# A change to a kernel

A Trainium2 kernel in raw Bass. Each change is traced through the code before it is run; then its result is given, and at the end why.

## The inputs

From the reference program:

~~~python
kernel_name = 'mk_gnn_preln_d2_gnn_r8_8da96c'
~~~

The reference program's inputs, by name, type and shape:

~~~text
x: float32 [1250, 512]
src: int32 [21250]
dst: int32 [21250]
edge_attr_20: float32 [21250, 20]
edge_attr_3: float32 [21250, 3]
edge_weight: float32 [21250]
L0_gnn_W_in2f_s: float32 [128, 128]
L0_gnn_W_in2f_v: float32 [128, 128]
L0_gnn_Wf1: float32 [20, 128]
L0_gnn_bf1: float32 [128]
L0_gnn_Wf2: float32 [128, 768]
L0_gnn_bf2: float32 [768]
L0_gnn_W1_s: float32 [256, 128]
L0_gnn_W1_v: float32 [256, 128]
L0_gnn_W2_s: float32 [128, 128]
L0_gnn_W2_v: float32 [128, 128]
L1_gnn_W1: float32 [128, 512]
L1_gnn_b1: float32 [128]
L1_gnn_W2: float32 [64, 128]
L1_gnn_b2: float32 [64]
L1_gnn_Wd1: float32 [128, 64]
L1_gnn_bd1: float32 [128]
L1_gnn_Wd2: float32 [256, 128]
L1_gnn_bd2: float32 [256]
L1_gnn_Wd3: float32 [512, 256]
L1_gnn_bd3: float32 [512]
~~~

## The kernel

This version passes the check below. Parts that the changes do not touch are left out, as marked.

~~~python
from contextlib import ExitStack
import numpy as np
import concourse.bass as bass
import concourse.mybir as mybir
F32 = mybir.dt.float32
BF16 = mybir.dt.bfloat16
F16 = mybir.dt.float16
I32 = mybir.dt.int32
U32 = mybir.dt.uint32
F32R = mybir.dt.float32r
ALU = mybir.AluOpType
ACT = mybir.ActivationFunctionType
AX_X = mybir.AxisListType.X
P = 128
N = 1250
NB = (N + P - 1) // P
NPAD = NB * P
LAST = N - (NB - 1) * P
E = 21250
EP, EC = 125, 170
SW = 64
SB = NPAD // SW
HALF = NPAD // 2
GT = 3
GROUPS = 62
NT = GROUPS * GT
assert NT >= (E + SB * (P - 1)) // P and GROUPS % 2 == 0
NTX = NT + 3 * GT
D = 512
C = 128
RBF = 20
RW = 32
CO, SRCL, KEYS, KEYD, DST = 20, 24, 25, 26, 27
NOBODY = 2000.0
Y0 = float(1.0 / np.sqrt(4.0 * np.pi))
Y1 = float(np.sqrt(3.0 / (4.0 * np.pi)))
EPS = 1e-5
UPPER = -(1 << 12)
UN = 2 * GT
TW = NTX + NTX % 2
BC = 10
BATCHES = EC // BC
assert BATCHES % 2 == 1 and EC % BC == 0
def gnn_kernel(nc, a, out):
    ctx = ExitStack()
    with ctx:
        def sem(name):
            return ctx.enter_context(nc.semaphore(name))
        def keep(name, shape, dt):
            return ctx.enter_context(nc.sbuf_tensor(name, shape, dt))
        rec_dram = nc.dram_tensor("rec_dram", [E + 1, RW], F32).ap()
        node_dram = nc.dram_tensor("node_dram", [NPAD, D], F32).ap()
        AGG = keep("AGG", [P, SB, D], F32)
        AT = keep("AT", [P, SB, HALF], F32)
        X = keep("X", [P, NB, D], F32)
        EIDX = keep("EIDX", [P, NTX], U32)
        FLUSH = keep("FLUSH", [1, NT // UN], I32)
        BLOCK = keep("BLOCK", [1, NT + 1], I32)
# ... lines 59 to 87 left out
def spread(ap, axis, n):
    shape = list(ap.shape)
    shape[axis] = n
    return ap.broadcast_to(shape)
class Chain:
    def __init__(self, engine, semaphore):
        self.engine, self.semaphore, self.count = engine, semaphore, 0
    def link(self, instruction):
        self.count += 1
        instruction.then_inc(self.semaphore, 1)
        self.engine.wait_ge(self.semaphore, self.count)
def prologue(nc, a, k):
    AGG, AT, X, EIDX, FLUSH = k["AGG"], k["AT"], k["X"], k["EIDX"], k["FLUSH"]
# ... lines 101 to 103 left out
    with ExitStack() as ctx:
        def sb(name, shape, dt):
            return ctx.enter_context(nc.sbuf_tensor("sort_" + name, shape, dt))
        def ps(name, shape, dt=F32):
            return ctx.enter_context(nc.psum_tensor("sort_" + name, shape, dt))
        def sem(name):
            return ctx.enter_context(nc.semaphore("sort_" + name))
        REC = sb("REC", [EP, EC, RW], F32)
# ... lines 112 to 124 left out
        MASK = maskflat.rearrange("p (b c) -> p b c", b=SB)
        scanflat = AGG[:, :, :].rearrange("p b d -> p (b d)")[0:EP, 0:SB * EC]
        SCAN = scanflat.rearrange("p (b c) -> p b c", b=SB)
# ... lines 128 to 164 left out
        H = spare[:, 0:2 * D].rearrange("p (i d) -> p i d", i=2)
        HT = spare[:, 2 * D:4 * D].rearrange("p (i c n) -> p i c n", i=2, c=4)
        GS = spare[:, 4 * D:6 * D].rearrange("p (i d) -> p i d", i=2)
# ... lines 168 to 219 left out
        def _(sp):
            sp.dma_start(srci[:, :], a["src"].rearrange("(p c) -> p c", p=EP)).then_inc(s_edges, 16)
            sp.dma_start(dsti[:, :], a["dst"].rearrange("(p c) -> p c", p=EP)).then_inc(s_edges, 16)
            sp.dma_start(dirs[:, :, :], a["edge_attr_3"].rearrange("(p c) i -> p c i", p=EP)).then_inc(s_dirs, 16)
            sp.dma_start(rcut[:, :], a["edge_weight"].rearrange("(p c) -> p c", p=EP)).then_inc(s_dirs, 16)
            sp.wait_ge(s_xzero, 1)
            sp.dma_start(X[:, 0:NB - 1, :],
                         a["x"][0:(NB - 1) * P, :].rearrange("(b p) d -> p b d", p=P)).then_inc(s_x, 16)
            sp.dma_start(X[0:LAST, NB - 1, :], a["x"][(NB - 1) * P:N, :]).then_inc(s_x, 16)
            for i, name in enumerate(("W_in2f_s", "W_in2f_v")):
                sp.dma_start(win[:, i, :], a["L0_gnn_" + name]).then_inc(s_raw, 16)
            sp.dma_start(w1raw[:, :], a["L1_gnn_W1"]).then_inc(s_raw, 16)
            sp.dma_start(w2raw[:, :], a["L1_gnn_W2"]).then_inc(s_raw, 16)
            for i in range(2):
                sp.dma_start(wd1raw[:, i, :], a["L1_gnn_Wd1"]).then_inc(s_raw, 16)
            sp.dma_start(wd2raw[:, :, :], a["L1_gnn_Wd2"].rearrange("(j p) n -> p j n", p=P)).then_inc(s_raw, 16)
            sp.dma_start(wd3raw[:, :, :], a["L1_gnn_Wd3"].rearrange("(j p) n -> p j n", p=P)).then_inc(s_raw, 16)
            sp.dma_start(wf2raw, a["L0_gnn_Wf2"][:, 0:D]).then_inc(s_raw, 16)
            for i in range(3):
                sp.dma_start(bf2r[i:i + 1, :], a["L0_gnn_bf2"][0:D].rearrange("(o n) -> o n", o=1)).then_inc(s_raw, 16)
            for b in range(NB):
                sp.wait_ge(s_gc, b + 1)
                sp.dma_start(node_dram[b * P:(b + 1) * P, :], GS[:, b % 2, :]).then_inc(s_gout[b % 2], 16)
            sp.wait_ge(s_rec, 1)
            sp.dma_start(rec_dram[1:E + 1, :].rearrange("(p c) w -> p c w", p=EP), REC[:, :, :]).then_inc(s_recs, 16)
            sp.dma_start(rec_dram[0:1, :], rec0[:, :]).then_inc(s_recs, 16)
            for i in range(2):
                sp.wait_ge(s_gout[i], 16 * (NB // 2))
            sp.wait_ge(s_recs, 32)
        @block.scalar
        def _(act):
# ... lines 251 to 275 left out
            def normalise(b):
                if b >= 2:
                    act.wait_ge(s_ht, b - 1)
                act.activation(H[:, b % 2, :], X[:, b, :], ACT.Relu, bias=shift[:, b:b + 1],
                               scale=rstd[:, b:b + 1]).then_inc(s_h, 1)
            def turned(b):
                act.wait_ge(s_ht, b + 1)
                if b >= 2:
                    act.wait_ge(s_g, b - 1)
                act.copy(HT[:, b % 2, :, :].rearrange("p c n -> p (c n)"), psT[:, b % 2, :]).then_inc(s_htc, 1)
            normalise(0)
            normalise(1)
# ... lines 288 to 297 left out
            for n, dst in enumerate((k["w1T"][:, :, :].rearrange("p c n -> p (c n)"), None,
                                     k["wd3T"][:, 0, :], k["wd3T"][:, 1, :])):
                act.wait_ge(s_wt, n + 1)
                if dst is not None:
                    act.copy(dst, psW[:, :]).then_inc(s_wtc, 1)
                else:
                    act.copy(k["w2T"][:, :], psW[:, 0:SW])
                    act.copy(k["wd1T"][:, :], psW[:, P:2 * P])
                    act.copy(k["wd2T"][:, :], psW[:, 2 * P:4 * P]).then_inc(s_wtc, 1)
            def scale_lanes(n, r):
                act.wait_ge(s_lane, n + 1)
                act.activation(lpart[:, r, :, :], lhot[:, r, :, :], ACT.Copy, scale=partno[0:EP, :]).then_inc(s_part, 1)
# ... lines 310 to 315 left out
        def _(pool):
            chain = Chain(pool, p_chain)
            pool.memset(X[:, NB - 1, :], 0.0).then_inc(s_xzero, 1)
            pool.memset(wf1[:, :, :], 0.0).then_inc(s_xzero, 1)
            pool.memset(k["epsc"][:, :], EPS)
            pool.memset(k["halfc"][:, :], 0.5)
            pool.memset(zeros[:, :], 0.0)
            pool.memset(ones3[:, :], 1.0)
            pool.memset(REC[:, :, DST + 1:RW], 0.0)
            chain.link(pool.memset(rec0[:, :], 0.0))
            chain.link(pool.memset(rec0[:, SRCL:KEYD + 1], NOBODY))
            pool.iota(iotab[:, :], [[1, SB]], base=0, channel_multiplier=0, allow_small_or_imprecise_dtypes=True)
            pool.iota(colno[:, :], [[1, EC]], base=1, channel_multiplier=0, allow_small_or_imprecise_dtypes=True)
            pool.iota(partno[:, :], [[0, 1]], base=0, channel_multiplier=1, allow_small_or_imprecise_dtypes=True)
            pool.iota(tcol[:, :], [[1, NT + 1]], base=0, channel_multiplier=0, allow_small_or_imprecise_dtypes=True)
            pool.iota(k["iota64"][:, :], [[1, SW]], base=0, channel_multiplier=0, allow_small_or_imprecise_dtypes=True)
            pool.iota(k["iotah"][:, :], [[1, HALF]], base=0, channel_multiplier=0, allow_small_or_imprecise_dtypes=True)
            chain.link(pool.memset(onesf[:, :], 1.0))
            chain.link(pool.affine_select(out=ident[:, :], in_=onesf[:, :], compare_op=ALU.is_equal, fill=0.0, base=0,
                                          pattern=[[-1, P]], channel_multiplier=1))
            pool.affine_select(out=upper[:, :], in_=onesf[:, :], compare_op=ALU.is_ge, fill=0.0, base=-1,
                               pattern=[[1, P]], channel_multiplier=-1).then_inc(s_const, 1)
            pool.wait_ge(s_const, 1)
            pool.sem_inc(s_iden, 1)
            pool.iota(steps[:, :, :], [[1, TW], [0, BC]], base=0, channel_multiplier=0,
                      allow_small_or_imprecise_dtypes=True).then_inc(s_steps, 1)
            pool.wait_ge(s_pos, 1)
            pool.memset(AT[:, :, :], 0.0).then_inc(p_zero, 1)
            pool.wait_ge(s_le, 1)
            for i in range(2):
                pool.wait_ge(s_gout[i], 16 * (NB // 2))
            pool.wait_ge(s_bias, 1)
            pool.memset(AGG[:, :, :], 0.0).then_inc(p_zero, 1)
            pool.wait_ge(p_zero, 2)
        @block.vector
        def _(dve):
# ... lines 352 to 356 left out
            link(dve.tensor_scalar(tmpi[:, :], srci[:, :], SW - 1, None, ALU.bitwise_and))
            dve.tensor_scalar(hi[:, :], dsti[:, :], float(HALF), None, ALU.is_ge).then_inc(v_chain, 1)
            chain.count += 1
            dve.tensor_copy(REC[:, :, SRCL], tmpi[:, :]).then_inc(v_chain, 1)
            chain.count += 1
            link(dve.tensor_copy(REC[:, :, DST].bitcast(U32), dsti[:, :]))
            dve.scalar_tensor_tensor(out=REC[:, :, KEYS], in0=hi[:, :], scalar=float(SW), in1=REC[:, :, SRCL],
                                     op0=ALU.mult, op1=ALU.add)
            dve.scalar_tensor_tensor(out=REC[:, :, KEYD], in0=hi[:, :], scalar=-float(HALF), in1=dsti[:, :],
                                     op0=ALU.mult, op1=ALU.add)
            dve.wait_ge(s_iden, 1)
# ... lines 368 to 415 left out
            link(dve.tensor_tensor(le, spread(tcol[:, :].rearrange("p (t o) -> p t o", o=1), 2, SB - 1),
                                   spread(incl[0:1, 0:SB - 1].rearrange("p (o b) -> p o b", o=1), 1, NT + 1), ALU.is_ge))
            link(dve.tensor_reduce(blkt[:, 1:NT + 2], le, AX_X, ALU.add))
            dve.sem_inc(s_le, 1)
            link(dve.tensor_scalar(blkt[:, 0:1], blkt[:, 1:2], 0.0, None, ALU.add))
            link(dve.memset(blkt[:, NT + 1:NT + 2], float(SB)))
            link(dve.tensor_tensor(neq[:, :], blkt[:, 0:NT + 1], blkt[:, 1:NT + 2], ALU.not_equal))
            for u in range(UN):
                last = dve.tensor_scalar(bits[:, :, u], neq[:, 0:NT].rearrange("p (i u) -> p i u", u=UN)[:, :, u],
                                         float(1 << u), None, ALU.mult)
            link(last)
            link(dve.tensor_reduce(mask[:, :], bits[:, :, :], AX_X, ALU.add))
            dve.tensor_copy(FLUSH[:, :], mask[:, :])
            dve.tensor_copy(k["BLOCK"][:, :], blkt[:, 0:NT + 1])
            dve.wait_ge(s_raw, 16 * 12)
            link(dve.tensor_copy(w2p.rearrange("p (k h f) -> p h f k", k=2, h=2),
# ... lines 432 to 453 left out
            def one_hots(n, r):
                dve.wait_ge(s_hotfree, n + 1)
                cols = bass.ds(BC * n, BC)
                dve.tensor_tensor(lhot[:, r, :, :], steps[0:EP, 0:P, :],
                                  spread(lane[:, cols].rearrange("p (o c) -> p o c", o=1), 1, P),
                                  ALU.is_equal).then_inc(s_lane, 1)
                dve.tensor_tensor(thot[:, r, :, :], steps[0:EP, :, :],
                                  spread(tile[:, cols].rearrange("p (o c) -> p o c", o=1), 1, TW), ALU.is_equal)
                dve.wait_ge(s_lane, n + 1)
                dve.tensor_tensor(lcol[:, r, :, :], lhot[:, r, :, :],
                                  spread(colno[0:EP, cols].rearrange("p (o c) -> p o c", o=1), 1, P),
                                  ALU.mult).then_inc(s_hot, 1)
# ... lines 466 to 473 left out
        def _(pe):
            pe.wait_ge(s_cnt, 1)
            pe.wait_ge(s_iden, 1)
            pe.matmul(psC[0:EP, 0:SB], upper[0:EP, 0:EP], cnt[:, :], start=True, stop=True)
            pe.matmul(psC[:, SB:2 * SB], onesf[0:EP, :], cnt[:, :], start=True, stop=True).then_inc(s_tot, 1)
            def transposes(b):
                pe.wait_ge(s_h, b + 1)
                if b >= 2:
                    pe.wait_ge(s_htc, b - 1)
                h = H[:, b % 2, :]
                hv = h[:, C:D].rearrange("p (c i) -> p i c", i=3)
                pe.transpose(psT[:, b % 2, 0:P], h[:, 0:C], ident[:, :])
                for i in range(3):
                    last = pe.transpose(psT[:, b % 2, P * (i + 1):P * (i + 2)], hv[:, i, :], ident[:, :])
                last.then_inc(s_ht, 1)
            pe.wait_ge(s_raw, 16 * 12)
            transposes(0)
            for b in range(NB):
                if b + 1 < NB:
                    transposes(b + 1)
                pe.wait_ge(s_htc, b + 1)
                if b >= 2:
                    pe.wait_ge(s_gc, b - 1)
                for c in range(4):
                    last = pe.matmul(psG[:, b % 2, P * c:P * (c + 1)], HT[:, b % 2, c, :], win[:, min(c, 1), :],
                                     start=True, stop=True)
                last.then_inc(s_g, 1)
            wd1v = wd1raw[:, :, :].rearrange("p i n -> p (i n)")
            jobs = [
                [(w1raw[:, P * j:P * j + P], P * j, P) for j in range(4)],
                [(w2raw[:, :], 0, SW), (wd1v, P, P), (wd2raw[:, 0, :], 2 * P, P), (wd2raw[:, 1, :], 3 * P, P)],
                [(wd3raw[:, j, 0:P], P * j, P) for j in range(4)],
                [(wd3raw[:, j, P:2 * P], P * j, P) for j in range(4)],
            ]
            for n, job in enumerate(jobs):
                if n:
                    pe.wait_ge(s_wtc, n)
                for src, at, rows in job:
                    last = pe.transpose(psW[:, at:at + rows], src, ident[0:rows, 0:rows])
                last.then_inc(s_wt, 1)
            pe.matmul(psE[:, 0:2 * TW], zeros[0:1, 0:P], zeros[0:1, 0:2 * TW], start=True, stop=False,
                      skip_group_check=True).then_inc(s_hotfree, 2)
            def place(n, r):
                pe.wait_ge(s_hot, n + 1)
                pe.wait_ge(s_part, n + 1)
                for c in range(BC):
                    pe.matmul(psE[:, 0:TW], lpart[:, r, :, c], thot[:, r, :, c], start=False, stop=False,
                              skip_group_check=True)
                    last = pe.matmul(psE[:, TW:2 * TW], lcol[:, r, :, c], thot[:, r, :, c], start=False, stop=False,
                                     skip_group_check=True)
                last.then_inc(s_hotfree, 1)
            with pe.Fori(0, BATCHES // 2) as i:
                for r in range(2):
                    place(2 * i + r, r)
            place(BATCHES - 1, 0)
            pe.matmul(psE[:, 0:2 * TW], zeros[0:1, 0:P], zeros[0:1, 0:2 * TW], start=False, stop=True,
                      skip_group_check=True).then_inc(s_perm, 1)
def edge_loop(nc, k):
    AGG, AT, EIDX, FLUSH, BLOCK = k["AGG"], k["AT"], k["EIDX"], k["FLUSH"], k["BLOCK"]
# ... lines 533 to 535 left out
    with ExitStack() as ctx:
        def sb(name, shape, dt):
            return ctx.enter_context(nc.sbuf_tensor("loop_" + name, shape, dt))
        def ps(name, shape, dt=F32):
            return ctx.enter_context(nc.psum_tensor("loop_" + name, shape, dt))
        def sem(name):
            return ctx.enter_context(nc.semaphore("loop_" + name))
# ... lines 543 to 556 left out
        khot = sb("khot", [P, 2, GT, P], BF16)
        dhot = sb("dhot", [P, 2, GT, HALF], BF16)
        along = sb("along", [P, 2, GT, C], F32)
        prod = sb("prod", [P, 2, 6, C], F32)
        zrow = sb("zrow", [1, D], BF16)
        zerof = sb("zerof", [P, D], F32)
        psW = ps("psW", [P, 2, D])
        psZ = ps("psZ", [P, D])
        psF = ps("psF", [P, D])
        psA = ps("psA", [P, D])
        psN = ps("psN", [P, 2, D])
        staged = sem("staged")
        rec_in = [sem(f"rec_in{q}") for q in range(2)]
# ... lines 570 to 582 left out
        keys_ready = sem("keys_ready")
        shot_ready = sem("shot_ready")
        along_begun = sem("along_begun")
        along_x = sem("along_x")
        along_ready = sem("along_ready")
        w_ready = sem("w_ready")
        prod_done = sem("prod_done")
        summed = sem("summed")
        copied = sem("copied")
        flushed = sem("flushed")
        counts_copied = sem("counts_copied")
        counts_flushed = sem("counts_flushed")
        zeroed = sem("zeroed")
        pool_turn = sem("pool_turn")
        block = ctx.enter_context(nc.Block())
        @block.gpsimd
        def _(pool):
            def gather_rec(q):
                for j in range(GT):
                    pool.indirect_dma_start(out=rec[:, q, j, :], out_offset=None, in_=rec_dram,
                                            in_offset=bass.IndirectOffsetOnAxis(ap=stage[:, q, j:j + 1], axis=0)
                                            ).then_inc(rec_in[q], 16)
            def gather_node(q):
                for j in range(GT):
                    pool.indirect_dma_start(out=node[:, q, j, :], out_offset=None, in_=node_dram,
                                            in_offset=bass.IndirectOffsetOnAxis(
                                                ap=rec[:, q, j, DST:DST + 1].bitcast(U32), axis=0)
                                            ).then_inc(node_in[q], 16)
            pool.wait_ge(staged, 1)
            gather_rec(0)
            pool.wait_ge(staged, 2)
            gather_rec(1)
            pool.wait_ge(rec_in[0], 16 * GT)
            gather_node(0)
            with pool.Fori(0, GROUPS // 2) as i:
                for q in range(2):
                    s = 2 * i + q
                    pool.wait_ge(rec_in[1 - q], 16 * GT * (i + 1 + q))
                    pool.wait_ge(prod_done, GT * s + 1)
                    pool.sem_inc(pool_turn, 1)
                    gather_node(1 - q)
                    pool.wait_ge(staged, s + 3)
                    pool.wait_ge(keys_ready, s + 1)
                    pool.wait_ge(shot_ready, s + 1)
                    pool.wait_ge(along_ready, s + 1)
                    pool.wait_ge(rec_turned, s + 1)
                    pool.wait_ge(node_in[q], 16 * GT * (i + 1))
                    pool.sem_inc(pool_turn, 1)
                    gather_rec(q)
            for q in range(2):
                pool.wait_ge(rec_in[q], 16 * GT * (GROUPS // 2 + 1))
            pool.wait_ge(node_in[0], 16 * GT * (GROUPS // 2 + 1))
        @block.scalar
        def _(act):
            def attributes():
                for j in range(GT):
                    rows = slice(RW * j, RW * j + RBF)
                    last = act.copy(fT[rows, :], psF[rows, 0:P])
                last.then_inc(fT_ready, 1)
            def soften(n):
                act.wait_ge(z_ready, n + 1)
                act.wait_ge(h_added, n + 1)
                act.activation(absz[:, :], psZ[:, 0:GT * P], ACT.Abs, bias=bf1c[:, 0:1]).then_inc(abs_done, 1)
                act.activation(relz[:, :], psZ[:, 0:GT * P], ACT.Relu, bias=bf1c[:, 0:1]).then_inc(z_used, 1)
                act.wait_ge(abs_done, n + 1)
                act.activation(expz[:, :], absz[:, :], ACT.Exp, scale=-1.0).then_inc(exp_done, 1)
                act.wait_ge(exp_done, n + 1)
                act.activation(logz[:, :], expz[:, :], ACT.Ln, bias=halfc[:, 0:1], scale=0.5).then_inc(soft_done, 1)
            def upper(q, n):
                act.wait_ge(h_cut, n + 1)
                act.copy(hu[:, q, :], hcut[:, :]).then_inc(hu_ready, 1)
            def factors(q, n, tiles):
                act.wait_ge(hot_ready, n + 1)
                for j in tiles:
                    for c in range(4):
                        last = act.activation(shot[:, q, j, c, :], hot[:, q, j, :], ACT.Copy,
                                              scale=rec[:, q, j, CO + c:CO + c + 1])
                if tiles[-1] == GT - 1:
                    last.then_inc(shot_ready, 1)
            def begin_along(q):
                for j in range(GT):
                    last = act.activation(along[:, q, j, :], node[:, q, j, C:2 * C], ACT.Copy,
                                          scale=rec[:, q, j, CO + 1:CO + 2])
                last.then_inc(along_begun, 1)
            def empty(t):
                b = act.value_load(BLOCK[0:1, bass.ds(t, 1)], min_val=0, max_val=SB - 1)
                act.wait_ge(summed, t + 1)
                act.copy(AT[:, bass.ds(b, 1), 0:D].rearrange("p o d -> p (o d)"), psN[:, 0, :])
                act.copy(AT[:, bass.ds(b, 1), D:HALF].rearrange("p o d -> p (o d)"),
                         psN[:, 1, 0:HALF - D]).then_inc(counts_copied, 1)
                act.wait_ge(counts_copied, t + 1)
                act.copy(psN[:, 0, :], zerof[:, :])
                act.copy(psN[:, 1, 0:HALF - D], zerof[:, 0:HALF - D]).then_inc(counts_flushed, 1)
            def flush(t, ended):
                with act.If(ended > 0):
                    empty(t)
                with act.Else():
                    act.wait_ge(summed, t + 1)
                    act.sem_inc(counts_copied, 1)
                    act.sem_inc(counts_flushed, 1)
            act.preload_act_table_set("natural_log_exp_and_others")
            act.wait_ge(zeroed, 3)
            act.wait_ge(rec_turned, 1)
            attributes()
            soften(0)
            upper(0, 0)
            act.wait_ge(node_in[0], 16 * GT)
            begin_along(0)
            factors(0, 0, (0, 1, 2))
            act.wait_ge(rec_turned, 2)
            act.wait_ge(z_ready, 1)
            attributes()
            with act.Fori(0, GROUPS // 2) as i:
                for q in range(2):
                    s = 2 * i + q
                    if q == 0:
                        ends = act.value_load(FLUSH[0:1, bass.ds(i, 1)], min_val=0, max_val=(1 << UN) - 1)
                    flush(UN * i + GT * q, (ends >> (GT * q)) & 1)
                    soften(s + 1)
                    factors(1 - q, s + 1, (0,))
                    upper(1 - q, s + 1)
                    flush(UN * i + GT * q + 1, (ends >> (GT * q + 1)) & 1)
                    factors(1 - q, s + 1, (1,))
                    act.wait_ge(node_in[1 - q], 16 * GT * (i + 1 + q))
                    begin_along(1 - q)
                    flush(UN * i + GT * q + 2, (ends >> (GT * q + 2)) & 1)
                    act.wait_ge(rec_turned, s + 3)
                    attributes()
                    factors(1 - q, s + 1, (2,))
            empty(NT)
        @block.vector
        def _(dve):
            def number(q, n):
                dve.tensor_copy(stage[:, q, :], EIDX[:, bass.ds(GT * n, GT)]).then_inc(staged, 1)
            def hots(q, n):
                dve.tensor_tensor(hot[:, q, :, :], spread(iota64[:, :].rearrange("p (o w) -> p o w", o=1), 1, GT),
                                  spread(rec[:, q, :, SRCL:SRCL + 1], 2, SW), ALU.is_equal).then_inc(hot_ready, 1)
            def keys(q):
                for j in range(GT):
                    dve.tensor_scalar(khot[:, q, j, :], iotah[:, 0:P], rec[:, q, j, KEYS:KEYS + 1], None, ALU.is_equal)
                    last = dve.tensor_scalar(dhot[:, q, j, :], iotah[:, :], rec[:, q, j, KEYD:KEYD + 1], None,
                                             ALU.is_equal)
                last.then_inc(keys_ready, 1)
            def add_hidden(n, first=False):
                dve.wait_ge(soft_done, n + 1)
                dve.wait_ge(z_used, n + 1)
                if not first:
                    dve.wait_ge(hr_ready, n)
                dve.tensor_tensor(hsum[:, :], relz[:, :], logz[:, :], ALU.add).then_inc(h_added, 1)
                dve.wait_ge(h_added, n + 2)
                if not first:
                    dve.wait_ge(hu_ready, n)
                dve.tensor_scalar(hcut[:, :].bitcast(I32), hsum[:, :].bitcast(I32), UPPER, None,
                                  ALU.bitwise_and).then_inc(h_cut, 1)
            def rest(q, n):
                dve.wait_ge(h_cut, n + 1)
                dve.tensor_tensor(hr[:, q, :], hsum[:, :], hcut[:, :], ALU.subtract).then_inc(hr_ready, 1)
            def end_along(q, n):
                dve.wait_ge(along_begun, n + 1)
                for i in (1, 2):
                    for j in range(GT):
                        if i == 2:
                            dve.wait_ge(along_x, GT * n + j + 1)
                        last = dve.scalar_tensor_tensor(out=along[:, q, j, :], in0=node[:, q, j, C * (1 + i):C * (2 + i)],
                                                        scalar=rec[:, q, j, CO + 1 + i:CO + 2 + i],
                                                        in1=along[:, q, j, :], op0=ALU.mult, op1=ALU.add)
                        if i == 1:
                            last.then_inc(along_x, 1)
                last.then_inc(along_ready, 1)
            def products(q, j, r):
                xs = spread(node[:, q, j, 0:C].rearrange("p (o f) -> p o f", o=1), 1, 2)
                dve.tensor_tensor(prod[:, r, 0:2, :], psW[:, r, 0:2 * C].rearrange("p (k f) -> p k f", k=2), xs, ALU.mult)
                dve.tensor_tensor(prod[:, r, 2, :], psW[:, r, 2 * C:3 * C], along[:, q, j, :], ALU.mult)
                xv = node[:, q, j, C:D].rearrange("p (i f) -> p i f", i=3)
                wd = spread(psW[:, r, 3 * C:4 * C].rearrange("p (o f) -> p o f", o=1), 1, 3)
                dve.tensor_tensor(prod[:, r, 3:6, :], wd, xv, ALU.mult).then_inc(prod_done, 1)
            def empty(t):
                b = dve.value_load(BLOCK[0:1, bass.ds(t, 1)], min_val=0, max_val=SB - 1)
                dve.wait_ge(summed, t + 1)
                dve.tensor_copy(AGG[:, bass.ds(b, 1), :].rearrange("p o d -> p (o d)"), psA[:, :]).then_inc(copied, 1)
                dve.wait_ge(copied, t + 1)
                dve.memset(psA[:, :], 0.0).then_inc(flushed, 1)
            def flush(t, ended):
                with dve.If(ended > 0):
                    empty(t)
                with dve.Else():
                    dve.wait_ge(summed, t + 1)
                    dve.sem_inc(copied, 1)
                    dve.sem_inc(flushed, 1)
            dve.memset(zrow[:, :], 0.0).then_inc(zeroed, 1)
            dve.memset(fT[:, :], 0.0).then_inc(zeroed, 1)
            dve.memset(zerof[:, :], 0.0).then_inc(zeroed, 1)
            number(0, 0)
            number(1, 1)
            dve.sem_inc(prod_done, 1)
            dve.sem_inc(h_added, 1)
            dve.wait_ge(rec_in[0], 16 * GT)
            number(0, 2)
# ... lines 781 to 785 left out
            with dve.Fori(0, GROUPS // 2) as i:
                for q in range(2):
                    s = 2 * i + q
                    for j in range(GT):
                        u = GT * q + j
                        t = UN * i + u
                        if u == 0:
                            ends = dve.value_load(FLUSH[0:1, bass.ds(i, 1)], min_val=0, max_val=(1 << UN) - 1)
                        if j == 0:
                            dve.wait_ge(along_ready, s + 1)
                        dve.wait_ge(w_ready, t + 1)
                        products(q, j, u % 2)
                        flush(t, (ends >> u) & 1)
                        if j == GT - 1:
                            end_along(1 - q, s + 1)
                        if j == 0:
                            dve.wait_ge(rec_in[1 - q], 16 * GT * (i + 1 + q))
                            hots(1 - q, s + 1)
                            number(1 - q, s + 3)
                        if j == 1:
                            add_hidden(s + 1)
                            rest(1 - q, s + 1)
                            keys(1 - q)
            empty(NT)
        @block.tensor
        def _(pe):
            def turn(q):
                pe.transpose(psF[0:GT * RW, 0:P], rec[:, q, :, :].rearrange("p j w -> p (j w)"),
                             ident[:, :]).then_inc(rec_turned, 1)
            def z():
                for j in range(GT):
                    last = pe.matmul(psZ[:, P * j:P * (j + 1)], wf1[:, j, :], fT[:, :], start=True, stop=True)
                last.then_inc(z_ready, 1)
            def filter_(q, j, r):
                pe.matmul(psW[:, r, :], ones3[:, :], bias3[:, :], start=True, stop=False)
                cols = slice(P * j, P * (j + 1))
                pe.matmul(psW[:, r, :], hu[:, q, cols], w2u[:, :], start=False, stop=False)
                pe.matmul(psW[:, r, :], hu[:, q, cols], w2r[:, :], start=False, stop=False)
                pe.matmul(psW[:, r, :], hr[:, q, cols], w2u[:, :], start=False, stop=True).then_inc(w_ready, 1)
            def open_sums(start, stop):
                pe.matmul(psA[:, :], zrow[:, 0:P], zrow[:, :], start=start, stop=stop, skip_group_check=True)
                pe.matmul(psN[:, 0, :], zrow[:, 0:P], zrow[:, :], start=start, stop=stop, skip_group_check=True)
                return pe.matmul(psN[:, 1, 0:HALF - D], zrow[:, 0:P], zrow[:, 0:HALF - D], start=start, stop=stop,
                                 skip_group_check=True)
            def add(dst, left, right):
                return pe.matmul(dst, left, right, start=False, stop=False, skip_group_check=True)
            def sums(q, j, r):
                def to(kind):
                    return psA[:, SW * kind:SW * (kind + 1)]
                add(to(0), prod[:, r, 0, :], shot[:, q, j, 0, :])
                add(psA[:, SW * 2:SW * 5], prod[:, r, 1, :], shot[:, q, j, 1:4, :].rearrange("p c w -> p (c w)"))
                add(to(1), prod[:, r, 2, :], hot[:, q, j, :])
                for i in range(3):
                    add(to(5 + i), prod[:, r, 3 + i, :], shot[:, q, j, 0, :])
            def counts(q, j):
                add(psN[:, 0, :], khot[:, q, j, :], dhot[:, q, j, 0:D])
                add(psN[:, 1, 0:HALF - D], khot[:, q, j, :], dhot[:, q, j, D:HALF]).then_inc(summed, 1)
            pe.wait_ge(zeroed, 2)
            open_sums(True, False).then_inc(summed, 1)
            pe.wait_ge(rec_in[0], 16 * GT)
            turn(0)
            pe.wait_ge(fT_ready, 1)
            z()
            pe.wait_ge(rec_in[1], 16 * GT)
            turn(1)
            pe.wait_ge(hu_ready, 1)
            pe.wait_ge(hr_ready, 1)
            filter_(0, 0, 0)
            with pe.Fori(0, GROUPS // 2) as i:
                for q in range(2):
                    s = 2 * i + q
                    for j in range(GT):
                        u = GT * q + j
                        t = UN * i + u
                        if j == 0:
                            pe.wait_ge(fT_ready, s + 2)
# ... lines 862 to 866 left out
                            turn(q)
                            pe.wait_ge(hu_ready, s + 2)
                            pe.wait_ge(hr_ready, s + 2)
                        pe.wait_ge(prod_done, t + 1)
                        filter_(q if j < GT - 1 else 1 - q, (j + 1) % GT, (u + 1) % 2)
                        if j == 0:
                            pe.wait_ge(keys_ready, s + 1)
                            pe.wait_ge(shot_ready, s + 1)
                        pe.wait_ge(prod_done, t + 2)
                        pe.wait_ge(flushed, t + 1)
                        sums(q, j, u % 2)
                        pe.wait_ge(counts_flushed, t + 1)
                        counts(q, j)
            pe.wait_ge(flushed, NT + 1)
            pe.wait_ge(counts_flushed, NT + 1)
            open_sums(False, True)
def epilogue(nc, out, k):
    AGG, AT, X, ident, onesf = k["AGG"], k["AT"], k["X"], k["ident"], k["onesf"]
    w1s, w1v, w2s, w2v = k["w1s"], k["w1v"], k["w2s"], k["w2v"]
    w1T, w2T, wd1T, wd2T, wd3T = k["w1T"], k["w2T"], k["wd1T"], k["wd2T"], k["wd3T"]
    b1c, b2c, bd1c, bd2c, bd3r, epsc, halfc = (k[n] for n in ("b1c", "b2c", "bd1c", "bd2c", "bd3r", "epsc", "halfc"))
    COLS = [(0, 512), (512, 512), (1024, 256)]
    OF = [range(0, 4), range(4, 8), range(8, 10)]
    TAIL = HALF - D
    CUT = 384
    CHUNKS = [range(0, NB // 2), range(NB // 2, NB)]
    with ExitStack() as ctx:
        def sb(name, shape, dt):
            return ctx.enter_context(nc.sbuf_tensor("end_" + name, shape, dt))
        def sem(name):
            return ctx.enter_context(nc.semaphore("end_" + name))
        ST = sb("ST", [P, NPAD], F32)
        VT = sb("VT", [P, 3, NPAD], F32)
# ... lines 900 to 906 left out
        H = sb("H", [P, 2, D], F32)
        dsum = sb("dsum", [P, HALF], F32)
        dinv = sb("dinv", [P, NPAD], F32)
        dcol = sb("dcol", [P, NB], F32)
        YO = sb("YO", [P, 2, D], F32)
        swap = sb("swap", [P, NB, HALF], F32)
        A = AT[:, :, :].rearrange("p (n two) c -> p n (two c)", two=2)
        agg = AGG[:, :, :].rearrange("p b d -> p (b d)")
        HT = agg[:, 0:4 * NPAD].rearrange("p (c n) -> p c n", c=4)
# ... lines 916 to 921 left out
        Z = absS[0:SW, :]
        SC = relS[:, :]
        bank = [ctx.enter_context(nc.psum_tensor(f"end_bank{i}", [P, D], F32)) for i in range(8)]
        SBANK, VBANK = bank[0:3], (bank[3], bank[6], bank[7], bank[2], bank[0], bank[1])
        XBANK = bank[4:6]
        TBANK, GBANK = (bank[1], bank[3]), (bank[0], bank[2])
# ... lines 928 to 958 left out
        def _(sp):
            sp.wait_ge(loops, 1)
            sp.dma_start(swap[0:SW, :, :], AT[SW:P, 0::2, :]).then_inc(swapped, 16)
            sp.dma_start(swap[SW:P, :, :], AT[0:SW, 1::2, :]).then_inc(swapped, 16)
            for b in range(NB):
                sp.wait_ge(y3_in, b + 1)
                rows = P if b < NB - 1 else LAST
                sp.dma_start(out[b * P:b * P + rows, :], YO[0:rows, b % 2, :]).then_inc(s_out[b % 2], 16)
            for i in range(2):
                sp.wait_ge(s_out[i], 16 * (NB // 2))
        @block.gpsimd
        def _(pool):
            chain = Chain(pool, pool_chain)
            pool.wait_ge(loops, 1)
            chain.link(pool.tensor_tensor(dsum[:, CUT:HALF], AT[:, 0, CUT:HALF], AT[:, 1, CUT:HALF], ALU.add))
            for b in range(2, SB):
                chain.link(pool.tensor_tensor(dsum[:, CUT:HALF], dsum[:, CUT:HALF], AT[:, b, CUT:HALF], ALU.add))
            pool.sem_inc(sum_pool, 1)
        @block.tensor
        def _(pe):
            def sums(kind, c0, n):
                return AGG[:, c0 // SW:(c0 + n) // SW, SW * kind:SW * (kind + 1)]
            for m, (c0, w) in enumerate(COLS):
                pe.matmul(SBANK[m][:, 0:w], w1s[:, 0, :], sums(0, c0, w), start=True, stop=False)
                pe.matmul(SBANK[m][:, 0:w], w1s[:, 1, :], sums(1, c0, w), start=False, stop=True).then_inc(s_mm, 1)
            def vectors(m):
                c0, w = COLS[m]
                pe.wait_ge(s_in, 3)
                for i in range(3):
                    n = 3 * m + i
                    if n >= 6:
                        pe.wait_ge(v_in, n - 5)
                    v = VBANK[n % 6]
                    pe.matmul(v[:, 0:w], w1v[:, 0, :], sums(2 + i, c0, w), start=True, stop=False)
                    pe.matmul(v[:, 0:w], w1v[:, 1, :], sums(5 + i, c0, w), start=False, stop=True).then_inc(v_mm, 1)
            def degrees():
                pe.wait_ge(sum_dve, 1)
                pe.wait_ge(sum_pool, 1)
                pe.wait_ge(v_in, 9)
                for hf in range(2):
                    rows = slice(SW * hf, SW * hf + SW)
                    pe.matmul(bank[1 + 2 * hf][:, :], onesf[rows, :], dsum[rows, 0:D], start=True, stop=True)
                    pe.matmul(bank[2 * hf][:, 0:TAIL], onesf[rows, :], dsum[rows, D:HALF], start=True, stop=True)
                    for d in range(NB // 2):
                        last = pe.matmul(bank[2 * hf][:, TAIL + d:TAIL + d + 1], dsum[rows, d * P:(d + 1) * P],
                                         onesf[rows, 0:1], start=True, stop=True)
                last.then_inc(deg_mm, 1)
# ... lines 1006 to 1024 left out
            def transposes(b):
                pe.wait_ge(h_ok, b + 1)
                if b >= 2:
                    pe.wait_ge(trc, b - 1)
                for c in range(4):
                    last = pe.transpose(TBANK[b % 2][:, P * c:P * (c + 1)], H[:, b % 2, P * c:P * (c + 1)], ident[:, :])
                last.then_inc(tr, 1)
# ... lines 1032 to 1044 left out
            def neighbours(banks, left, rows, m, done):
                c0, w = COLS[m]
                for b in range(NB):
                    last = pe.matmul(banks[m][0:rows, 0:w], left[:, b, :], A[:, b, c0:c0 + w],
                                     start=(b == 0), stop=(b == NB - 1))
                last.then_inc(done, 1)
            def second(m):
                pe.wait_ge(l1_in, m + 1)
                for b in OF[m]:
                    if b >= 2:
                        pe.wait_ge(g2_in, b - 1)
                    pe.matmul(GBANK[b % 2][:, 0:SW], H1T[:, b * P:(b + 1) * P], w2T[:, :], start=True,
                              stop=True).then_inc(g2_mm, 1)
# ... lines 1058 to 1066 left out
            def decode1(m):
                c0, w = COLS[m]
                pe.wait_ge(l2_in, m + 1)
                pe.matmul(Y1BANK[m][:, 0:w], wd1T[0:SW, :], Z[:, c0:c0 + w], start=True, stop=True).then_inc(y1_mm, 1)
            def decode2(m):
                c0, w = COLS[m]
                pe.wait_ge(y1_in, m + 1)
                for n in range(2):
                    if m:
                        pe.wait_ge(y2_in, 2 * m + n - 1)
                    pe.matmul(Y2BANK[n][:, 0:w], wd2T[:, P * n:P * n + P], Y1T[:, c0:c0 + w], start=True,
                              stop=True).then_inc(y2_mm, 1)
            def decode3(m):
                pe.wait_ge(y2_in, 2 * m + 2)
                for b in OF[m]:
                    if b >= 3:
                        pe.wait_ge(y3_in, b - 2)
                    y, cols = Y3BANK[b % 3], slice(b * P, (b + 1) * P)
                    pe.matmul(y[:, :], Y2T[:, 0, cols], wd3T[:, 0, :], start=True, stop=False)
                    pe.matmul(y[:, :], Y2T[:, 1, cols], wd3T[:, 1, :], start=False, stop=True).then_inc(y3_mm, 1)
            pe.wait_ge(g2_in, NB)
            neighbours(L2BANK, N2, SW, 0, l2_mm)
# ... lines 1089 to 1101 left out
        def _(act):
# ... lines 1103 to 1112 left out
            for c0, w in COLS:
                for i in range(3):
                    act.wait_ge(v_mm, n + 1)
                    act.copy(VT[:, i, c0:c0 + w], VBANK[n % 6][:, 0:w]).then_inc(v_in, 1)
                    n += 1
            act.wait_ge(sum_dve, 1)
            act.wait_ge(sum_pool, 1)
            act.wait_ge(swapped, 32)
            act.copy(AT[0:SW, 1::2, :], swap[0:SW, :, :]).then_inc(restored, 1)
            act.wait_ge(deg_mm, 1)
            for hf in range(2):
                last = act.activation(dcol[:, NB // 2 * hf:NB // 2 * (hf + 1)], bank[2 * hf][:, TAIL:TAIL + NB // 2], ACT.Sqrt)
            last.then_inc(dcol_sqrt, 1)
            for hf in range(2):
                at = HALF * hf
                act.activation(dinv[:, at:at + D], bank[1 + 2 * hf][:, :], ACT.Sqrt)
                last = act.activation(dinv[:, at + D:at + HALF], bank[2 * hf][:, 0:TAIL], ACT.Sqrt)
            last.then_inc(row_sqrt, 1)
            def deviations(m):
                blocks = slice(CHUNKS[m][0], CHUNKS[m][-1] + 1)
                act.wait_ge(var_ok, m + 1)
                act.activation(std[:, blocks], mv[:, blocks, 1], ACT.Sqrt, bias=epsc[:, 0:1]).then_inc(std_ok, 1)
                act.wait_ge(ln_ok, m + 1)
            def normalise(b):
                if b == CHUNKS[1][0]:
                    deviations(1)
                if b >= 2:
                    act.wait_ge(tr, b - 1)
                act.activation(H[:, b % 2, :], X[:, b, :], ACT.Relu, bias=shift[:, b:b + 1],
                               scale=rstd[:, b:b + 1]).then_inc(h_ok, 1)
            def turned(b):
                act.wait_ge(tr, b + 1)
                act.copy(HT[:, :, b * P:(b + 1) * P],
                         TBANK[b % 2][:, :].rearrange("p (c n) -> p c n", c=4)).then_inc(trc, 1)
            deviations(0)
# ... lines 1148 to 1159 left out
            def first_out(m):
                c0, w = COLS[m]
                act.wait_ge(l1_scaled, m + 1)
                act.activation(H1T[:, c0:c0 + w], SC[:, c0:c0 + w], ACT.Relu, bias=b1c[:, 0:1]).then_inc(l1_in, 1)
            def second_in(m):
                for b in OF[m]:
                    act.wait_ge(g2_mm, b + 1)
                    act.activation(N2[:, b, :], GBANK[b % 2][:, 0:SW], ACT.Copy, scale=dcol[:, b:b + 1]).then_inc(g2_in, 1)
# ... lines 1168 to 1173 left out
            def second_out(m):
                c0, w = COLS[m]
                act.wait_ge(l2_scaled, m + 1)
                act.activation(Z[:, c0:c0 + w], SC[0:SW, c0:c0 + w], ACT.Identity, bias=b2c[0:SW, 0:1]).then_inc(l2_in, 1)
            def decoded(m):
                c0, w = COLS[m]
                act.wait_ge(y1_mm, m + 1)
                act.activation(Y1T[:, c0:c0 + w], Y1BANK[m][:, 0:w], ACT.Relu, bias=bd1c[:, 0:1]).then_inc(y1_in, 1)
                for n in range(2):
                    act.wait_ge(y2_mm, 2 * m + n + 1)
                    act.activation(Y2T[:, n, c0:c0 + w], Y2BANK[n][:, 0:w], ACT.Relu,
                                   bias=bd2c[:, n:n + 1]).then_inc(y2_in, 1)
# ... lines 1186 to 1192 left out
        def _(dve):
            chain = Chain(dve, v_chain)
            for b in range(SB):
                hf = b * SW // HALF
                rows = slice(SW * hf, SW * hf + SW)
                col = b * SW - HALF * hf
# ... lines 1199 to 1204 left out
            def update(b):
                x = XBANK[b % 2]
                dve.wait_ge(x_mm, b + 1)
                dve.tensor_tensor(X[:, b, 0:C], x[:, 0:C], X[:, b, 0:C], ALU.add)
                xv = X[:, b, C:D].rearrange("p (d i) -> p i d", i=3)
                dve.tensor_tensor(xv, x[:, C:D].rearrange("p (i d) -> p i d", i=3), xv, ALU.add).then_inc(x_new, 1)
                dve.wait_ge(x_new, b + 1)
                return dve.bn_stats(stats[:, b, :], X[:, b, :])
            def variances(m):
                for b in CHUNKS[m]:
                    last = dve.bn_aggr(mv[:, b, :], stats[:, b, :])
                last.then_inc(var_ok, 1)
            def scales(m):
                blocks = slice(CHUNKS[m][0], CHUNKS[m][-1] + 1)
                dve.wait_ge(std_ok, m + 1)
                chain.link(dve.reciprocal(rstd[:, blocks], std[:, blocks]))
                dve.scalar_tensor_tensor(out=shift[:, blocks], in0=mv[:, blocks, 0], scalar=-1.0, in1=rstd[:, blocks],
                                         op0=ALU.mult, op1=ALU.mult).then_inc(ln_ok, 1)
# ... lines 1223 to 1258 left out
_INS = ["x", "src", "dst", "edge_attr_20", "edge_attr_3", "edge_weight",
# ... lines 1260 to 1263 left out
def kernel(**inputs):
# ... lines 1265 to 1270 left out
    for name in _INS:
        v = _np.ascontiguousarray(inputs[name])
        arrays[f"in_{name}_dram"] = v
        args[name] = nc.dram_tensor(f"in_{name}_dram", v.shape, _mybir.dt.from_np(v.dtype), kind="ExternalInput").ap()
    out = nc.dram_tensor("out_0_dram", (N, D), _mybir.dt.float32, kind="ExternalOutput").ap()
# ... lines 1276 to 1279 left out
~~~

## The check

Each version is built for the chip and then run in the instruction-level simulator with its race detector on. The run must end, and the outputs must be finite and agree with the reference within bounds. A version can fail by a data race, a semaphore race, a deadlock, NaN or inf, wrong values, a read of memory that it has not written, or a refusal by the build. The simulator fills memory that was never written with NaN and refuses most reads of bytes that still belong to an earlier tile. The race detector takes semaphore waits and drains, with what follows from them, as order. Queue order serves between TensorE's matmuls and transposes, except in the row-tile case below; on another engine it does not order a compute instruction's write after an earlier compute instruction's read, whatever the distance. It also counts as data races, when nothing orders them, two engines on one PSUM bank and 32-partition quadrant, reads included; two matmuls from different row tiles of one tiling mode into one bank and quadrant; and two Pool instructions in which different Q7 cores both read or both write the same 16 partitions, the cores being counted from each operand's start partition. A wait on an engine's compute instruction covers its earlier compute instructions. Most reads of SBUF or PSUM bytes last written under another tensor's name are refused, padding included.

## Change 1, to the kernel above

~~~diff
--- before.py
+++ after.py
@@ -589,9 +589,9 @@
         prod_done = sem("prod_done")
         summed = sem("summed")
         copied = sem("copied")
-        flushed = sem("flushed")
+        flushed = [sem(f"flushed{r}") for r in range(2)]
         counts_copied = sem("counts_copied")
-        counts_flushed = sem("counts_flushed")
+        counts_flushed = [sem(f"counts_flushed{r}") for r in range(2)]
         zeroed = sem("zeroed")
         pool_turn = sem("pool_turn")
         block = ctx.enter_context(nc.Block())
@@ -664,22 +664,22 @@
                     last = act.activation(along[:, q, j, :], node[:, q, j, C:2 * C], ACT.Copy,
                                           scale=rec[:, q, j, CO + 1:CO + 2])
                 last.then_inc(along_begun, 1)
-            def empty(t):
+            def empty(t, r):
                 b = act.value_load(BLOCK[0:1, bass.ds(t, 1)], min_val=0, max_val=SB - 1)
-                act.wait_ge(summed, t + 1)
+                act.wait_ge(summed, t + 2)
                 act.copy(AT[:, bass.ds(b, 1), 0:D].rearrange("p o d -> p (o d)"), psN[:, 0, :])
                 act.copy(AT[:, bass.ds(b, 1), D:HALF].rearrange("p o d -> p (o d)"),
                          psN[:, 1, 0:HALF - D]).then_inc(counts_copied, 1)
                 act.wait_ge(counts_copied, t + 1)
                 act.copy(psN[:, 0, :], zerof[:, :])
-                act.copy(psN[:, 1, 0:HALF - D], zerof[:, 0:HALF - D]).then_inc(counts_flushed, 1)
-            def flush(t, ended):
+                act.copy(psN[:, 1, 0:HALF - D], zerof[:, 0:HALF - D]).then_inc(counts_flushed[r], 1)
+            def flush(t, r, ended):
                 with act.If(ended > 0):
-                    empty(t)
+                    empty(t, r)
                 with act.Else():
+                    act.sem_inc(counts_copied, 1)
                     act.wait_ge(summed, t + 1)
-                    act.sem_inc(counts_copied, 1)
-                    act.sem_inc(counts_flushed, 1)
+                    act.sem_inc(counts_flushed[r], 1)
             act.preload_act_table_set("natural_log_exp_and_others")
             act.wait_ge(zeroed, 3)
             act.wait_ge(rec_turned, 1)
@@ -697,19 +697,20 @@
                     s = 2 * i + q
                     if q == 0:
                         ends = act.value_load(FLUSH[0:1, bass.ds(i, 1)], min_val=0, max_val=(1 << UN) - 1)
-                    flush(UN * i + GT * q, (ends >> (GT * q)) & 1)
+                    flush(UN * i + GT * q, GT * q % 2, (ends >> (GT * q)) & 1)
                     soften(s + 1)
+                    act.wait_ge(summed, GT * s + 2)
                     factors(1 - q, s + 1, (0,))
                     upper(1 - q, s + 1)
-                    flush(UN * i + GT * q + 1, (ends >> (GT * q + 1)) & 1)
+                    flush(UN * i + GT * q + 1, (GT * q + 1) % 2, (ends >> (GT * q + 1)) & 1)
                     factors(1 - q, s + 1, (1,))
                     act.wait_ge(node_in[1 - q], 16 * GT * (i + 1 + q))
                     begin_along(1 - q)
-                    flush(UN * i + GT * q + 2, (ends >> (GT * q + 2)) & 1)
+                    flush(UN * i + GT * q + 2, (GT * q + 2) % 2, (ends >> (GT * q + 2)) & 1)
                     act.wait_ge(rec_turned, s + 3)
                     attributes()
                     factors(1 - q, s + 1, (2,))
-            empty(NT)
+            empty(NT, NT % 2)
         @block.vector
         def _(dve):
             def number(q, n):
@@ -756,19 +757,18 @@
                 xv = node[:, q, j, C:D].rearrange("p (i f) -> p i f", i=3)
                 wd = spread(psW[:, r, 3 * C:4 * C].rearrange("p (o f) -> p o f", o=1), 1, 3)
                 dve.tensor_tensor(prod[:, r, 3:6, :], wd, xv, ALU.mult).then_inc(prod_done, 1)
-            def empty(t):
+            def empty(t, r):
                 b = dve.value_load(BLOCK[0:1, bass.ds(t, 1)], min_val=0, max_val=SB - 1)
-                dve.wait_ge(summed, t + 1)
+                dve.wait_ge(summed, t + 2)
                 dve.tensor_copy(AGG[:, bass.ds(b, 1), :].rearrange("p o d -> p (o d)"), psA[:, :]).then_inc(copied, 1)
                 dve.wait_ge(copied, t + 1)
-                dve.memset(psA[:, :], 0.0).then_inc(flushed, 1)
-            def flush(t, ended):
+                dve.memset(psA[:, :], 0.0).then_inc(flushed[r], 1)
+            def flush(t, r, ended):
                 with dve.If(ended > 0):
-                    empty(t)
+                    empty(t, r)
                 with dve.Else():
-                    dve.wait_ge(summed, t + 1)
                     dve.sem_inc(copied, 1)
-                    dve.sem_inc(flushed, 1)
+                    dve.sem_inc(flushed[r], 1)
             dve.memset(zrow[:, :], 0.0).then_inc(zeroed, 1)
             dve.memset(fT[:, :], 0.0).then_inc(zeroed, 1)
             dve.memset(zerof[:, :], 0.0).then_inc(zeroed, 1)
@@ -794,11 +794,13 @@
                         if j == 0:
                             dve.wait_ge(along_ready, s + 1)
                         dve.wait_ge(w_ready, t + 1)
+                        dve.wait_ge(summed, t + 1)
                         products(q, j, u % 2)
-                        flush(t, (ends >> u) & 1)
+                        flush(t, u % 2, (ends >> u) & 1)
                         if j == GT - 1:
                             end_along(1 - q, s + 1)
                         if j == 0:
+                            dve.wait_ge(summed, t + 2)
                             dve.wait_ge(rec_in[1 - q], 16 * GT * (i + 1 + q))
                             hots(1 - q, s + 1)
                             number(1 - q, s + 3)
@@ -806,7 +808,7 @@
                             add_hidden(s + 1)
                             rest(1 - q, s + 1)
                             keys(1 - q)
-            empty(NT)
+            empty(NT, NT % 2)
         @block.tensor
         def _(pe):
             def turn(q):
@@ -841,7 +843,7 @@
                 add(psN[:, 0, :], khot[:, q, j, :], dhot[:, q, j, 0:D])
                 add(psN[:, 1, 0:HALF - D], khot[:, q, j, :], dhot[:, q, j, D:HALF]).then_inc(summed, 1)
             pe.wait_ge(zeroed, 2)
-            open_sums(True, False).then_inc(summed, 1)
+            open_sums(True, False).then_inc(summed, 2)
             pe.wait_ge(rec_in[0], 16 * GT)
             turn(0)
             pe.wait_ge(fT_ready, 1)
@@ -873,12 +875,12 @@
                             pe.wait_ge(keys_ready, s + 1)
                             pe.wait_ge(shot_ready, s + 1)
                         pe.wait_ge(prod_done, t + 2)
-                        pe.wait_ge(flushed, t + 1)
+                        pe.wait_ge(flushed[u % 2], UN // 2 * i + u // 2 + 1)
                         sums(q, j, u % 2)
-                        pe.wait_ge(counts_flushed, t + 1)
+                        pe.wait_ge(counts_flushed[u % 2], UN // 2 * i + u // 2 + 1)
                         counts(q, j)
-            pe.wait_ge(flushed, NT + 1)
-            pe.wait_ge(counts_flushed, NT + 1)
+            pe.wait_ge(flushed[NT % 2], NT // 2 + 1)
+            pe.wait_ge(counts_flushed[NT % 2], NT // 2 + 1)
             open_sums(False, True)
 def epilogue(nc, out, k):
     AGG, AT, X, ident, onesf = k["AGG"], k["AT"], k["X"], k["ident"], k["onesf"]
~~~

### Trace

1. The diff, hunk by hunk.
 - Declarations: `flushed` and `counts_flushed` become pairs indexed by tile parity.
 - ACT `empty`/`flush`: take `r`; `empty` waits `summed >= t + 2`; Else bumps `counts_copied` before its wait `summed >= t + 1`.
 - ACT loop: parity arguments; new `act.wait_ge(summed, GT * s + 2)` before the first `factors`; `empty(NT, NT % 2)`.
 - DVE `empty`/`flush`: the same offset; Else loses its wait.
 - DVE loop: new `dve.wait_ge(summed, t + 1)` before `products`, and `summed >= t + 2` at j == 0 before `hots`; `empty(NT, NT % 2)`.
 - PE: `open_sums` increments `summed` by 2; in-loop and final waits use the parity semaphores.

2. What does `summed` mean now? Opening gives 2, and `counts(t)` leaves t + 3. So `summed >= t + 2` means that counts(t-1) has completed, and `t + 1` means counts(t-2). The old base was 1, with `t + 1` meaning counts(t-1). Both `empty` functions therefore keep their old meaning. For t = 0 the waits are 2 and 1, both met by the opening. For NT = 186 the wait is 188 = 2 + 186, which is reached. An increment of 2 on a matmul has the form of the prologue's `.then_inc(s_hotfree, 2)`.

3. Do the parity thresholds match? PE waits for `UN // 2 * i + u // 2 + 1` = 3i + u//2 + 1, and t = 6i + u.
 - t = 0: [0] >= 1. t = 1: [1] >= 1. t = 2: [0] >= 2.
 - i = 30, u = 5, t = 185: [1] >= 90 + 2 + 1 = 93 belongs to t = 185, i.e. its 93rd odd tile. That needs i = 30, since GROUPS // 2 = 31 trips run i = 0..30; odd tiles 1..185 number 93.
 - Final: `NT // 2 + 1` = 94 on [0]; even tiles 0..184 give 93, and `empty(NT, 0)` adds one.
 On ACT, `GT * q % 2` parses as (3q) % 2, so q = 1 gives 1, 0, 1 for tiles 3, 4, 5, equal to u % 2. The numbers agree.

4. Can two increments of one parity semaphore be confused? The `flushed[r]` increment for t follows `dve.wait_ge(summed, t + 1)`, hence counts(t-2), and PE passed `flushed[r]` for t-2 before that. A memset at t-1 may still be running when the Else of t increments, but it signals the other semaphore. For `counts_flushed[r]`, the Else has its own `summed >= t + 1` before the increment, and `empty` waits for more. Each parity semaphore is thus never more than one increment ahead of the PE wait. This is what the split is for, and it holds.

5. Does bumping `counts_copied` before the wait disturb anything? Only ACT increments and waits on it. After an `empty`, `act.wait_ge(counts_copied, t + 1)` settles the copy's increment before the next bump. `copied` on DVE has the same form. Neither is seen by another engine.

6. `prod` has two slots: may products(t) overwrite a slot that sums(t-2) still reads? Formerly flush(t-1) supplied that order. Now the line directly before, `dve.wait_ge(summed, t + 1)`, requires counts(t-2), which follows sums(t-2) on PE; the Trainium skill's TensorE page states that matmuls complete in program order. For t = 2 the wait is 3, i.e. counts(0). The slot is free.

7. What else relied on the DVE wait removed from Else? `hots(1 - q, s + 1)` overwrites `hot` that PE reads through tile 3s-1. The j == 0 wait `t + 2` = 3s + 2 means counts(3s-1). ACT's reads of that `hot` ended before `shot_ready`, which PE had awaited for that group. `keys` and `rest` come at j == 1, later on the same queue behind that wait, so `khot`, `dhot` and `hr` of group s-1 are finished. `end_along` waits `along_begun`, whose producer stands after ACT's wait in step 8.

8. What relied on the stronger ACT wait? `factors(1 - q, s + 1, ...)` writes `shot` read by sums through tile 3s-1. `act.wait_ge(summed, GT * s + 2)` is exactly counts(3s-1). `upper` writes `hu` after it; the filters of group s-1 ended before counts(3s-1). `begin_along` rewrites `along` last read by products(3s-1); PE needed `prod_done >= 3s + 1` before sums(3s-1), so those reads are over.
 `soften(s + 1)` stands before the new wait. Its buffers are held by `z_ready`, `h_added`, `abs_done` and `exp_done`, none of them changed. `attributes` rewrites `fT` after `soften` saw `z_ready`, so z() of s+1 has read it.

9. PSUM: could an engine meet PE in `psA` or `psN`? The emptying reads wait for counts(t-1). DVE's memset waits `copied`, ACT's clearing copies wait `counts_copied`. PE's sums(t) then waits `flushed[u % 2]`, and counts(t) waits `counts_flushed[u % 2]`; the increments sit on the last clear. With an Else at t, an earlier clear at t-1 was awaited by PE before sums(t-1) in `psA` or before counts(t-1) in `psN`, so running ahead is harmless. Bit 0 of trip 0 is zero, since `blkt[0]` is copied from `blkt[1]`; flush(0) touches no bank. Clears write zero, and the has_written bits stay set from the opening matmuls.

10. Does a cycle appear? DVE at t = 3s waits for counts(3s-1) after it has itself issued products(3s-1) and flushed 3s-1. That count also needs ACT's flush(3s-1), in ACT's previous trip, which needs at most counts(3s-2). ACT's new wait for counts(3s-1) needs DVE work before t = 3s and ACT work of earlier trips, the flushes included. PE's next-group waits (`fT_ready`, `hu_ready`) come after those counts or depend on `upper`, which needs counts(3s-1) and `h_cut`. `add_hidden` at j == 1 needs `soften`, whose preceding flush(3s) needs at most counts(3s-1). Lines 862 to 866 are left out; the printed neighbours do not add a waiting edge from this change. No cycle forms.

11. Weighing. No fault was found in order, count or meaning. The riskiest access is products(t) writing `prod[:, r]` without the former Else wait; the new `dve.wait_ge(summed, t + 1)` closes it. Next is `shot`, closed by `act.wait_ge(summed, GT * s + 2)`. The forecast is that the version passes.

Verdict before the run: it passes the check (chance of passing: 91 in 100).

### Result

The version passed the check.

## Why change 1 passed

A near version failed with a semaphore race:

~~~text
SemaphoreRace: DVE (I-1637) increments semaphore 166:loop_flushed from 10 to 11 and is not ordered after PE (I-1858)'s wait for it >= 10, which can be met by DVE (I-1576) (incremented it to 10) and also by this update: on hardware the wait may pass after either.
~~~

From that version to this one (the hunks that bear on the fault; 2 others are left out):

~~~diff
--- before.py
+++ after.py
@@ -590,7 +590,7 @@
         summed = sem("summed")
         copied = sem("copied")
-        flushed = sem("flushed")
+        flushed = [sem(f"flushed{r}") for r in range(2)]
         counts_copied = sem("counts_copied")
-        counts_flushed = sem("counts_flushed")
+        counts_flushed = [sem(f"counts_flushed{r}") for r in range(2)]
         zeroed = sem("zeroed")
         pool_turn = sem("pool_turn")
@@ -673,11 +673,12 @@
                 act.wait_ge(counts_copied, t + 1)
                 act.copy(psN[:, 0, :], zerof[:, :])
-                act.copy(psN[:, 1, 0:HALF - D], zerof[:, 0:HALF - D]).then_inc(counts_flushed, 1)
-            def flush(t, ended):
+                act.copy(psN[:, 1, 0:HALF - D], zerof[:, 0:HALF - D]).then_inc(counts_flushed[r], 1)
+            def flush(t, r, ended):
                 with act.If(ended > 0):
-                    empty(t)
+                    empty(t, r)
                 with act.Else():
                     act.sem_inc(counts_copied, 1)
-                    act.sem_inc(counts_flushed, 1)
+                    act.wait_ge(summed, t + 1)
+                    act.sem_inc(counts_flushed[r], 1)
             act.preload_act_table_set("natural_log_exp_and_others")
             act.wait_ge(zeroed, 3)
@@ -697,18 +698,18 @@
                     if q == 0:
                         ends = act.value_load(FLUSH[0:1, bass.ds(i, 1)], min_val=0, max_val=(1 << UN) - 1)
-                    flush(UN * i + GT * q, (ends >> (GT * q)) & 1)
+                    flush(UN * i + GT * q, GT * q % 2, (ends >> (GT * q)) & 1)
                     soften(s + 1)
                     act.wait_ge(summed, GT * s + 2)
                     factors(1 - q, s + 1, (0,))
                     upper(1 - q, s + 1)
-                    flush(UN * i + GT * q + 1, (ends >> (GT * q + 1)) & 1)
+                    flush(UN * i + GT * q + 1, (GT * q + 1) % 2, (ends >> (GT * q + 1)) & 1)
                     factors(1 - q, s + 1, (1,))
                     act.wait_ge(node_in[1 - q], 16 * GT * (i + 1 + q))
                     begin_along(1 - q)
-                    flush(UN * i + GT * q + 2, (ends >> (GT * q + 2)) & 1)
+                    flush(UN * i + GT * q + 2, (GT * q + 2) % 2, (ends >> (GT * q + 2)) & 1)
                     act.wait_ge(rec_turned, s + 3)
                     attributes()
                     factors(1 - q, s + 1, (2,))
-            empty(NT)
+            empty(NT, NT % 2)
         @block.vector
         def _(dve):
@@ -757,16 +758,16 @@
                 wd = spread(psW[:, r, 3 * C:4 * C].rearrange("p (o f) -> p o f", o=1), 1, 3)
                 dve.tensor_tensor(prod[:, r, 3:6, :], wd, xv, ALU.mult).then_inc(prod_done, 1)
-            def empty(t):
+            def empty(t, r):
                 b = dve.value_load(BLOCK[0:1, bass.ds(t, 1)], min_val=0, max_val=SB - 1)
                 dve.wait_ge(summed, t + 2)
                 dve.tensor_copy(AGG[:, bass.ds(b, 1), :].rearrange("p o d -> p (o d)"), psA[:, :]).then_inc(copied, 1)
                 dve.wait_ge(copied, t + 1)
-                dve.memset(psA[:, :], 0.0).then_inc(flushed, 1)
-            def flush(t, ended):
+                dve.memset(psA[:, :], 0.0).then_inc(flushed[r], 1)
+            def flush(t, r, ended):
                 with dve.If(ended > 0):
-                    empty(t)
+                    empty(t, r)
                 with dve.Else():
                     dve.sem_inc(copied, 1)
-                    dve.sem_inc(flushed, 1)
+                    dve.sem_inc(flushed[r], 1)
             dve.memset(zrow[:, :], 0.0).then_inc(zeroed, 1)
             dve.memset(fT[:, :], 0.0).then_inc(zeroed, 1)
@@ -796,5 +797,5 @@
                         dve.wait_ge(summed, t + 1)
                         products(q, j, u % 2)
-                        flush(t, (ends >> u) & 1)
+                        flush(t, u % 2, (ends >> u) & 1)
                         if j == GT - 1:
                             end_along(1 - q, s + 1)
@@ -875,10 +876,10 @@
                             pe.wait_ge(shot_ready, s + 1)
                         pe.wait_ge(prod_done, t + 2)
-                        pe.wait_ge(flushed, t + 1)
+                        pe.wait_ge(flushed[u % 2], UN // 2 * i + u // 2 + 1)
                         sums(q, j, u % 2)
-                        pe.wait_ge(counts_flushed, t + 1)
+                        pe.wait_ge(counts_flushed[u % 2], UN // 2 * i + u // 2 + 1)
                         counts(q, j)
-            pe.wait_ge(flushed, NT + 1)
-            pe.wait_ge(counts_flushed, NT + 1)
+            pe.wait_ge(flushed[NT % 2], NT // 2 + 1)
+            pe.wait_ge(counts_flushed[NT % 2], NT // 2 + 1)
             open_sums(False, True)
 def epilogue(nc, out, k):
~~~

The weak place is the run-ahead that the change allows. DVE's Else no longer waits, and DVE's wait before `products` asks only for `summed >= t + 1`, which is counts(t-2). So DVE can signal tile t while PE has not yet passed its wait for tile t-1.

With one `flushed` semaphore this breaks. In the near version's message, PE's wait for `loop_flushed` >= 10 can be met by the increment from 9 to 10 and also by the one from 10 to 11, and nothing orders the later increment after that wait or after the increment to 10. The rule: an increment must be ordered after any earlier wait that it could also meet, or after the increments which that wait counted.

Among the lines that differ are `flushed = [sem(f"flushed{r}") for r in range(2)]` and `pe.wait_ge(flushed[u % 2], UN // 2 * i + u // 2 + 1)`. The next increment of one parity is tile t+2's, and `dve.wait_ge(summed, t + 1)`, taken there as t + 3, puts it behind counts(t), which PE issues after its wait for tile t.

On ACT the Else's `act.wait_ge(summed, t + 1)` before `act.sem_inc(counts_flushed[r], 1)` does the same. The original kernel was protected by the full wait for counts(t-1) in both Else branches.

On a chip. No chip run of this version is shown, and a pass in the simulator leaves that open.

The trace in hindsight. The forecast was right, by the right cause. Step 4 decided it: each parity semaphore is at most one increment ahead of PE's wait. Steps 6 to 8 close the buffer risks with the added `summed` waits. Recounted: 93 even and 93 odd tiles, final thresholds 94, last `empty` wait 188.

Step 10 is true in "which needs at most counts(3s-2)": flush(3s-1) needs counts(3s-2) if it empties, but only counts(3s-3) in Else, so the bound itself stands; Step 10 left the omitted PE lines open, and the run settles that no deadlock arises in the simulator.

To carry over. When a wait is relaxed so that a producer may run one tile further ahead, check whether its next increment can meet the consumer's earlier wait while ordered neither after that wait nor after the increments it counted; here two semaphores by parity suffice because a remaining wait limits the lead to one tile.
